# A change to a kernel

A Trainium2 kernel in raw Bass. Each change is traced through the code before it is run; then its result is given, and at the end why.

## The inputs

From the reference program:

~~~python
kernel_name = 'mk_conv_preact_d2_conv_nchw128_r2_6216d5'
~~~

The reference program's inputs, by name, type and shape:

~~~text
x: float32 [2, 64, 128, 128]
L0_conv_e0b0c1: float32 [64, 64, 3, 3]
L0_conv_e0b0c2: float32 [64, 64, 3, 3]
L0_conv_e0b1c1: float32 [64, 64, 3, 3]
L0_conv_e0b1c2: float32 [64, 64, 3, 3]
L0_conv_e1b0c1: float32 [64, 64, 3, 3]
L0_conv_e1b0c2: float32 [64, 64, 3, 3]
L0_conv_e1b0ds: float32 [64, 64, 1, 1]
L0_conv_e1b1c1: float32 [64, 64, 3, 3]
L0_conv_e1b1c2: float32 [64, 64, 3, 3]
L0_conv_e2b0c1: float32 [64, 64, 3, 3]
L0_conv_e2b0c2: float32 [64, 64, 3, 3]
L0_conv_e2b0ds: float32 [64, 64, 1, 1]
L0_conv_e2b1c1: float32 [64, 64, 3, 3]
L0_conv_e2b1c2: float32 [64, 64, 3, 3]
L0_conv_dec0w: float32 [64, 64, 2, 2]
L0_conv_dec1w: float32 [64, 64, 2, 2]
L1_conv_w_off: float32 [18, 64, 3, 3]
L1_conv_b_off: float32 [18]
L1_conv_w_def: float32 [64, 64, 3, 3]
~~~

## The kernel

This version passes the check below. Parts that the changes do not touch are left out, as marked.

~~~python
from contextlib import ExitStack
import numpy as np
import concourse.bass as bass
from concourse import mybir
F32 = mybir.dt.float32
BF16 = mybir.dt.bfloat16
I32 = mybir.dt.int32
ACT = mybir.ActivationFunctionType
ALU = mybir.AluOpType
AX = mybir.AxisListType
P = 128
BN_S = float(1.0 / np.sqrt(1.0 + 0.001))
IMAGES, CH, H0, W0 = 2, 64, 128, 128
BANK = 512
RING = 4
GN_EPS = 1e-5
BLOCKS = 4
K = 3
# ... lines 19 to 43 left out
PAIRED = ["e0b0c1", "e0b0c2", "e0b1c1", "e0b1c2"]
CONV3 = ["e1b0c1", "e1b0c2", "e1b1c1", "e1b1c2", "e2b0c1", "e2b0c2", "e2b1c1", "e2b1c2"]
W_AT = {name: n for n, name in enumerate(CONV3)}
TERMS = 4
V1, V2, V3, V4 = range(TERMS)
CHUNK = 8
PARTS_OF = 4
STEPS_OF = PARTS_OF * len(PAIRED)
# ... lines 52 to 55 left out
CHUNKS_OF = [[0, 1, 2, 3], [1, 2, 3, 0], [2, 1, 0, 3], [1, 2, 3, 0]]
MADE_IN = [[0, 1, 2, 3]] + CHUNKS_OF[:3]
def chunks_needed(i, chunk, ky):
    chunks = [chunk] + ([chunk - 1] if ky == 0 and chunk > 0 else []) + ([chunk + 1] if ky == 2 and chunk < PARTS_OF - 1 else [])
    return max(MADE_IN[i].index(c) + 1 for c in chunks)
def rows_by_need(i, chunk):
    edge = lambda ky: (ky == 0 and chunk == 0 and i > 0) or (ky == 2 and chunk == PARTS_OF - 1)
    return sorted(range(K), key=lambda ky: (edge(ky), chunks_needed(i, chunk, ky), ky != 1))
# ... lines 64 to 96 left out
def tiles_needed(prev, prev_level, step, level, stride):
    lo, hi = level.step * step * stride - 1, (level.step * (step + 1) - 1) * stride + 1
    rows = [r % prev_level.rows for r in range(lo, hi + 1) if stride == 1 or r < prev_level.rows]
    return 2 * max(ORDER[prev].index(r // prev_level.step) + 1 for r in rows)
# ... lines 101 to 114 left out
ACT_AT, ACT_TILES = {}, 0
for _n, _t in [("e1b0c1", 8), ("e1ds", 4), ("e1b1c1", 8), ("e2b0c1", 2), ("e2ds", 1),
               ("e2b1c1", 2), ("dec0", 4), ("dec1", 16), ("off", 8)]:
    ACT_AT[_n] = ACT_TILES
    ACT_TILES += _t
# ... lines 120 to 126 left out
def build(nc, x, w4, w3, wds, wdec, woff, boff, wdef, wtaps, gmat, ident, sel, rampc, selg, places, out):
    es = ExitStack()
    with es:
# ... lines 130 to 157 left out
        u4 = m("u4", [P, len(PAIRED), TERMS, K, CH])
# ... lines 159 to 167 left out
        stage = m("stage", [P, 2, 2, CHUNK, W0 + 2])
        tmp = Map(m.at)("tmp", [P, 4, BANK])
        mid = m("mid", [P, 2, 2, BANK])
        V_ROW = 4 * 2 * TERMS * PAIR_W
        low, turn, mids, high = Map(m.at), Map(m.at + V_HIGH * V_ROW), Map(m.at + V_HIGH * V_ROW), Map(m.at + V_ROWS * V_ROW)
        V = m("v", [P, V_HIGH + V_ROWS, 2, TERMS, PAIR_W])
# ... lines 174 to 214 left out
        g_x1 = m3("g_x1", [CH, BANK])
        g_out = m3("g_out", [CH, BANK])
        psum = E(nc.psum_tensor("psum", [P, 8, BANK], F32))
        TURN_BANK, STAT_BANK = RING, RING + 2
        def sem(name):
            return E(nc.semaphore(name))
        w_in = sem("w_in")
        c_in = sem("c_in")
        x_in = [sem(f"x_in{q}") for q in range(4)]
        raw_in = [sem(f"raw_in{q}") for q in range(2)]
        x1_out = sem("x1_out")
        pe_tiles = sem("pe_tiles")
        act_tiles = sem("act_tiles")
        dve_tiles = sem("dve_tiles")
        dve_step = sem("dve_step")
        stat_cols = sem("stat_cols")
        stat_sum = sem("stat_sum")
        var_ready = sem("var_ready")
        root_ready = sem("root_ready")
        cross_made = sem("cross_made")
        stats_in = sem("stats_in")
        rows_free = sem("rows_free")
        freed = sem("freed")
        raw_added = sem("raw_added")
        final_rows = sem("final_rows")
        borders = sem("borders")
        half_borders = sem("half_borders")
        turn_borders = sem("turn_borders")
        cleared = sem("cleared")
        w4_in = sem("w4_in")
        u_step = sem("u_step")
        u_made = sem("u_made")
        gn_ready = sem("gn_ready")
        normed = sem("normed")
        last_row = sem("last_row")
        v_made = [sem(f"v{v + 1}_made") for v in range(TERMS)]
        halo_top = sem("halo_top")
        halo_bottom = sem("halo_bottom")
        m2_made = sem("m2_made")
        m3_made = sem("m3_made")
        m2_copied = sem("m2_copied")
        minus_made = sem("minus_made")
        plus_made = sem("plus_made")
        odd_made = sem("odd_made")
        even_made = sem("even_made")
        odd_taken = sem("odd_taken")
        even_taken = sem("even_taken")
        x_relu = sem("x_relu")
        x_halo = sem("x_halo")
        turn_ready = sem("turn_ready")
        turn_done = sem("turn_done")
        turn_taken = sem("turn_taken")
        pm_out = [sem(f"pm_out{i}") for i in range(SLOTS)]
        off_ready = sem("off_ready")
        pool_step = sem("pool_step")
        off_split = sem("off_split")
        parts_out = [sem(f"parts_out{i}") for i in range(SLOTS)]
        pads_in = sem("pads_in")
        edge_dist = sem("edge_dist")
        edge_abs = sem("edge_abs")
        edge_hats = sem("edge_hats")
        edge_step = sem("edge_step")
        edge_step_dve = sem("edge_step_dve")
        edge_made = sem("edge_made")
        edge_taken = sem("edge_taken")
        val_cleared = sem("val_cleared")
        sel_in = sem("sel_in")
        offs_in = [sem(f"offs_in{i}") for i in range(2)]
        win_in = [sem(f"win_in{i}") for i in range(2)]
        x1_in = [sem(f"x1_in{i}") for i in range(2)]
        dist_made = sem("dist_made")
        dist_abs = sem("dist_abs")
# ... lines 287 to 313 left out
        g_stored = sem("g_stored")
        MARGIN_SEMS = [x1_out, *pm_out[0:2], *out_done, g_stored, *parts_out[0:2]]
        MARGIN, ONE = 16, 1
        ONE_SEMS = [final_rows, raw_added, g_hats, g_conv, g_sampled, g_abs, g_sum, g_taken]
        x1d = nc.dram_tensor("x1d", [IMAGES, CH, H0, W0], F32, kind="Internal").ap()
        pixd = nc.dram_tensor("pixd", [IMAGES, PADH, PHASES, QUADS, CH], F32, kind="Internal").ap()
        offd = nc.dram_tensor("offd", [IMAGES, ODD_AT, STRIPS + 2, PARTS * 2 * PS * HALF_W], BF16, kind="Internal").ap()
        RELU, IDENT = ACT.Relu, ACT.Identity
        def bank(b):
            return psum[:, b, :]
        def by_rows(ap, level):
            return ap.rearrange("p (r w) -> p r w", w=level.side)
        def band(t, level, slot, step):
            r0 = 1 + level.step * step
            return t[:, slot, r0:r0 + level.step, 1:1 + level.side]
        def eight_rows(t, n):
            r0 = 1 + 8 * (n % 2)
            return t[:, n // 2, r0:r0 + 8, 1:1 + HALF.side]
        def quarter(t, n):
            return t[:, n // 2, 1 + 16 * (n % 2):17 + 16 * (n % 2), 1:129]
        def v_rows(i, row, n):
            return V[:, V_AT[i] + 1 + row:V_AT[i] + 1 + row + n]
        def term(rows, v):
            at, sign = ((0, 2), (1, 2), (2, 1), (1, 3))[v], (-1, 1, -1, -1)[v]
            a, b = (rows[:, :, :, c:c + 2 * PAIR_W - 1:2] for c in at)
            return a, b, ALU.add if sign > 0 else ALU.subtract
        def pair_banks(n, odd):
            first = 4 * (n % 2) + (0 if odd else 2)
            return psum[:, first:first + 2, :]
        def pair_rows(n, odd):
            return pair_banks(n, odd).rearrange("p s (r j) -> p s r j", j=PAIR_W)
        def every_other(rows, odd):
            return rows[:, :, :, 1 + odd:1 + odd + 2 * PAIR_W - 1:2]
        def x_chunk(chunk, first=0, n=CHUNK):
            r0 = 1 + CHUNK * chunk + first
            return X[:, :, r0:r0 + n, :]
        def margins(eng):
            n = 0
            for b in range(IMAGES):
                for row, quad in ((0, 0), (HALO + H0, QUADS - 1)):
                    above = pixd[b, row:row + HALO].rearrange("r s q c -> (r s q c)").rearrange("(p f) -> p f", p=P)
                    eng.dma_start(above, zeros[:, 0:above.shape[1]]).then_inc(MARGIN_SEMS[n], MARGIN)
                    beside = pixd[b, HALO:HALO + H0, 2 * (quad == 0):2 * (quad == 0) + 2, quad, :]
                    eng.dma_start(beside, zeros[:, 0:2 * CH].rearrange("r (s c) -> r s c", c=CH)
                                  ).then_inc(MARGIN_SEMS[n + 1], MARGIN)
                    n += 2
                for strip in (0, STRIPS + 1):
                    eng.dma_start(offd[b, 0:OFFC, strip, :], zeros_b[0:OFFC]).then_inc(pads_in, 16)
        def settled(eng):
            eng.sem_inc(carried, 1)
        def general(eng, unit, end=None):
            eng.wait_ge(flag_set, 1)
            wanted = eng.value_load(flag[0:1, 0:1], min_val=0, max_val=1)
            with eng.If(wanted > 0):
                with eng.Fori(0, IMAGES) as b:
                    with eng.Fori(0, TILES8) as t:
                        for opar in range(2):
                            unit(b, t, opar, b * (2 * TILES8) + (2 * t + opar))
                if end is not None:
                    end()
        def group_taken(s, g):
            if g in ACT_GROUPS:
                return vals_act, (len(ACT_GROUPS) + 1) * s + (ACT_GROUPS.index(g) + 1)
            return vals_dve, len(DVE_GROUPS) * s + (DVE_GROUPS.index(g) + 1)
        def copy_group(j, g, copy):
            g0, g1 = GROUP_BLOCKS[g]
            at, w = 4 + 2 * (g % 2), PS * (g1 - g0)
            src = psum[:, at:at + 2, 0:TAPS * PS * COLS].rearrange("p h (m y) -> p h m y", y=COLS)[:, :, :, 0:w]
            dst = val[:, j, :, 1:1 + W0].rearrange("p m (h y) -> p h m y", y=HALF_W)[:, :, :, PS * g0:PS * g0 + w]
            return copy(dst, src)
        def dist_slot(j, n):
            return (UNITS * j + n) % 2
# ... lines 386 to 389 left out
        def _(sp):
# ... lines 391 to 398 left out
            def raw_rows(b, q):
                if q >= 2:
                    sp.wait_ge(raw_added, ONE + (b * 4 + q - 1))
                else:
                    sp.wait_ge(raw_added, ONE + (b * 4))
                    settled(sp)
                    sp.wait_ge(even_made, b * STEPS_OF + STEPS_OF)
# ... lines 406 to 415 left out
            def store_pixels(b, n):
                sp.wait_ge(turn_taken, b * 16 + (2 * n + 4))
# ... lines 418 to 477 left out
            def weights(b):
                sp.wait_ge(even_made, b * STEPS_OF + 3 * PARTS_OF)
# ... lines 480 to 538 left out
            sp.wait_ge(act_tiles, IMAGES * ACT_TILES + RING)
# ... lines 540 to 589 left out
                    with sp.Fori(0, CHUNKS) as y:
                        n = u * (TAPS * CHUNKS) + (k * CHUNKS + y)
                        sp.wait_ge(g_sampled, ONE + (n))
                        for phase in range(PHASES):
                            src = pixd[bass.ds(b, 1), bass.ds(YSTEP * y + HALO, YSTEP), phase, 1:1 + PATCHES, :]
                            sp.dma_start(g_rows[PATCHES * phase:PATCHES * (phase + 1)],
                                         src.rearrange("b r w c -> w (b r) c")).then_inc(g_rows_in, 16)
                sp.wait_ge(g_sum, ONE + (u + 1))
                sp.dma_start(rows(out), g_out[:].rearrange("c (i w) -> c i w", w=W0)).then_inc(g_stored, 16)
            sp.wait_ge(strip_sum, STRIPS + 1)
            sp.dma_start(g_sel[:], selg).then_inc(g_const, 16)
            sp.dma_start(g_wdef[:], wdef).then_inc(g_const, 16)
            def g_end():
                sp.wait_ge(g_stored, MARGIN + 16 * 2 * TILES8 * IMAGES)
            general(sp, g_unit, g_end)
            sp.wait_ge(g_const, 48)
        @block.tensor
        def _(pe):
            def evicted(b, layer, tiles):
                if layer in ACT_AT:
                    pe.wait_ge(act_tiles, b * ACT_TILES + (RING + ACT_AT[layer] + tiles))
                else:
                    pe.wait_ge(dve_tiles, b * DVE_TILES + (DVE_AT[layer] + tiles))
                settled(pe)
            def bank_free(b, at):
                if at < RING:
                    pe.wait_ge(act_tiles, b * ACT_TILES + (at + 1))
                    settled(pe)
                else:
                    layer, t = LAYER_OF[at - RING]
                    evicted(b, layer, t + 1)
            def rows_in(src, level, stride, loc, slot, step, tap):
                ky, kx = divmod(tap, K)
                r0, rows, side = level.step * step * stride + ky, level.step * stride, level.side * stride
                return src[CH * loc:CH * loc + CH, slot, r0:r0 + rows:stride, kx:kx + side:stride]
            def term_rows(b, i, chunk, v, ky):
                pe.wait_ge(v_made[v], b * STEPS_OF + (PARTS_OF * i + chunks_needed(i, chunk, ky)))
                if ky == 0 and chunk == 0:
                    pe.wait_ge(halo_top, b * len(PAIRED) + (i + 1))
                if ky == K - 1 and chunk == PARTS_OF - 1:
                    pe.wait_ge(halo_bottom, b * len(PAIRED) + (i + 1))
                settled(pe)
            def products(i, n, chunk, v, ky, odd, start, stop):
                at = V_AT[i] + CHUNK * chunk + ky
                for rg in range(2):
                    for cg in range(2):
                        half = slice(CH * rg, CH * rg + CH)
                        o = pair_banks(n, odd)[CH * cg:CH * cg + CH, rg].rearrange("p (r j) -> p r j", j=PAIR_W)
                        mm = pe.matmul(o, u4[half, i, v, ky, :], V[half, at:at + CHUNK, cg, v, :], start=start, stop=stop,
                                       skip_group_check=True)
                return mm
            def inner(b, i, p):
                n, chunk = PARTS_OF * i + p, CHUNKS_OF[i][p]
                kys = rows_by_need(i, chunk)
                for few in (kys[:2], kys[2:]):
                    for v, odd, taken, made in ((V2, True, odd_taken, m2_made), (V3, False, even_taken, m3_made)):
                        for ky in few:
                            if ky == kys[0]:
                                pe.wait_ge(taken, b * STEPS_OF + (n + 1))
                            term_rows(b, i, chunk, v, ky)
                            mm = products(i, n, chunk, v, ky, odd, ky == kys[0], ky == kys[2])
                        if ky == kys[2]:
                            mm.then_inc(made, 1)
            def outer(b, i, p):
                n, chunk = PARTS_OF * i + p, CHUNKS_OF[i][p]
                kys = rows_by_need(i, chunk)
                for v, odd, seed, made in ((V4, True, minus_made, odd_made), (V1, False, plus_made, even_made)):
                    pe.wait_ge(seed, b * STEPS_OF + (n + 1))
                    for ky in kys:
                        term_rows(b, i, chunk, v, ky)
                        mm = products(i, n, chunk, v, ky, odd, False, ky == kys[2])
                    mm.then_inc(made, 1)
            def paired(b, i):
# ... lines 663 to 665 left out
                for p in range(2, PARTS_OF):
                    inner(b, i, p)
                    outer(b, i, p - 1)
                outer(b, i, PARTS_OF - 1)
            def x_made(b, step):
                if step is None:
                    pe.wait_ge(x_relu, b * (2 * PARTS_OF) + 2 * PARTS_OF)
# ... lines 673 to 675 left out
                pe.wait_ge(x_relu, b * (2 * PARTS_OF) + (PARTS_OF + max(CHUNKS_OF[3].index(c) + 1 for c in chunks)))
# ... lines 677 to 679 left out
            def conv3(b, layer, src, src_level, level, prev, stride=1):
                for pos, step in enumerate(ORDER[layer]):
                    at = PE_AT[layer] + 2 * pos
                    if prev is None:
                        x_made(b, step)
                        pe.wait_ge(odd_taken, b * STEPS_OF + (STEPS_OF + 1))
                        pe.wait_ge(even_taken, b * STEPS_OF + (STEPS_OF + 1))
# ... lines 687 to 689 left out
                    if layer in DVE_AT and at + 1 - RING >= 0 and LAYER_OF[at + 1 - RING][0] != LAYER_OF[at - RING][0]:
                        bank_free(b, at)
                    for tap in range(TAPS):
                        for rg in range(2):
                            for cg in range(2):
                                slot = cg
                                o = psum[CH * cg:CH * cg + CH, (at + rg) % RING, 0:level.cols]
# ... lines 697 to 701 left out
            def shortcut(b, layer, src, level, which, prev):
                if level is QUART:
                    evicted(b, prev, TILES_OF[prev])
                    bank_free(b, PE_AT[layer])
                    o = bank(PE_AT[layer] % RING).rearrange("p (s r w) -> p s r w", s=2, w=level.side)
# ... lines 707 to 709 left out
                for t in range(4):
# ... lines 711 to 716 left out
                    pe.matmul(by_rows(bank(at % RING), level), wdss[:, which, :], rows, start=True,
                              stop=True).then_inc(pe_tiles, 1)
            def deconv0(b):
                evicted(b, "e2b1c2", 2)
                for u in range(4):
                    at = PE_AT["dec0"] + u
                    bank_free(b, at)
                    o = bank(at % RING).rearrange("p (s r w) -> p s r w", s=2, w=QUART.side)
                    pe.matmul(o, wdecs[:, 0, u, :], QX[:, :, 1:1 + QUART.rows, 1:1 + QUART.side], start=True,
                              stop=True).then_inc(pe_tiles, 1)
            def deconv1(b):
                pe.wait_ge(dve_tiles, b * DVE_TILES + (DVE_AT["dec0"] + 4))
                settled(pe)
                for n in range(4):
                    for u in range(4):
                        at = PE_AT["dec1"] + 4 * n + u
                        bank_free(b, at)
                        pe.matmul(by_rows(bank(at % RING), HALF), wdecs[:, 1, u, :], eight_rows(HX, n),
# ... lines 735 to 740 left out
            def offsets(b, batch):
# ... lines 742 to 745 left out
                for tap in range(TAPS):
# ... lines 747 to 749 left out
                    for rg in range(2):
                        for j in range(4):
                            o = psum[ODD_AT * j:ODD_AT * j + ODD_AT, (at + rg) % RING, :]
# ... lines 753 to 757 left out
            def turns(b, n):
                pe.wait_ge(turn_taken, b * 16 + (n + 1))
# ... lines 760 to 767 left out
            with pe.Fori(0, IMAGES) as b:
                group_sums(2 * b)
                pe.wait_ge(u_made, 1)
                pe.wait_ge(turn_taken, b * 16 + 2)
                pe.wait_ge(act_tiles, b * ACT_TILES + RING)
# ... lines 773 to 795 left out
            def distances(s, r, slot, count, n):
                j, ky = r % 2, n // K
                if n == 0 and r == 0:
                    pe.wait_ge(offs_in[slot], count)
# ... lines 800 to 803 left out
                lo = HALF_W * (PS * (r + 1) + 1 - ky)
# ... lines 805 to 816 left out
            def sample_group(s, j, count, g):
                if g == 0:
                    pe.wait_ge(win_in[j], count)
# ... lines 820 to 895 left out
            def weigh_taps(j, ks, twos, banks):
                for k in ks:
                    ky, kx = divmod(k, K)
                    for two in twos:
                        for b in range(IMAGES):
# ... lines 901 to 904 left out
                            if two == 0 and ky == 1:
# ... lines 906 to 910 left out
                            slot = 1 - j if two == 0 and ky == 0 else j
                            r0 = PS * k + (2 if two == 0 and ky == 0 else 0 if two == 0 else ky)
# ... lines 913 to 916 left out
            def strip_step(s, r, win_count, slot, count, last=False):
                for n in range(UNITS):
                    if not last:
                        distances(s + 1, (r + 1) % QUAD, slot, count, n)
# ... lines 921 to 938 left out
            pe.wait_ge(act_tiles, IMAGES * ACT_TILES + RING)
# ... lines 940 to 989 left out
        def _(act):
            def relu_rows(b, layer, dst, level):
                for pos, step in enumerate(ORDER[layer]):
                    for slot in range(2):
                        at = PE_AT[layer] + 2 * pos + slot
                        act.wait_ge(pe_tiles, b * PE_TILES + (at + 1))
                        src = by_rows(psum[:, at % RING, 0:level.cols], level)
# ... lines 997 to 1004 left out
                        ins.then_inc(act_tiles, 1)
            def shortcut_rows(b, layer, dst, level):
                if level is QUART:
                    act.wait_ge(pe_tiles, b * PE_TILES + (PE_AT[layer] + 1))
                    src = bank(PE_AT[layer] % RING).rearrange("p (s r w) -> p s r w", s=2, w=level.side)
                    act.activation(dst[:, :, 1:1 + level.rows, 1:1 + level.side], src, ACT.Copy,
                                   scale=BN_S).then_inc(act_tiles, 1)
                    return
                for t in range(4):
                    at = PE_AT[layer] + t
                    act.wait_ge(pe_tiles, b * PE_TILES + (at + 1))
                    act.activation(eight_rows(dst, t), by_rows(bank(at % RING), level),
                                   ACT.Copy, scale=BN_S).then_inc(act_tiles, 1)
            def relu_tmp(b, layer, tiles, scale):
                for t in range(tiles):
# ... lines 1020 to 1025 left out
                    act.activation(tmp[:, t % 4, :], bank(at % RING), RELU, scale=scale).then_inc(act_tiles, 1)
            def root(n):
                act.wait_ge(var_ready, n + 1)
                act.activation(gn[:, 6:7], gn[:, 5:6], ACT.Sqrt).then_inc(root_ready, 1)
            def load_x(b, q):
                act.wait_ge(rows_free, b * 4 + q + 1)
                act.wait_ge(x1_out, MARGIN + (b * 8 * 16))
                for loc in range(2):
                    r0 = 32 * (2 * (q // 2) + loc) + 16 * (q % 2)
                    src = x[bass.ds(b, 1), :, r0:r0 + 16, :].rearrange("b c r w -> (b c) r w")
                    act.dma_start(quarter(X, q)[CH * loc:CH * loc + CH], src).then_inc(x_in[q], 16)
            def take_offsets(b, n):
                at = PE_AT["off"] + n
                src, slot = bank(at % RING), n % SLOTS
                act.wait_ge(pe_tiles, b * PE_TILES + (at + 1))
                act.wait_ge(off_split, b * 8 + (n + 1))
                act.wait_ge(parts_out[slot], MARGIN + (b * 32 + 16 * (n // SLOTS)))
                by_half = src.rearrange("p (r h x) -> p r h x", h=2, x=HALF_W)
                act.activation(off32[:, slot, :].rearrange("p (h r x) -> p r h x", h=2, x=HALF_W), by_half, IDENT,
                               bias=boffs[:, 0:1])
                act.activation(offp[:, slot, 0, :].rearrange("p (h r x) -> p r h x", h=2, x=HALF_W), by_half, IDENT,
                               bias=boffs[:, 0:1])
                act.activation(offa[:], src, ACT.Abs, bias=boffs[:, 0:1]).then_inc(act_tiles, 1)
                act.wait_ge(act_tiles, b * ACT_TILES + (RING + ACT_AT["off"] + n + 1))
                act.activation(offa[:], offa[:], RELU, bias=boffs[:, 1:2],
                               accum_out=excess[:, bass.ds(b, 1), n:n + 1].rearrange("p b t -> p (b t)")).then_inc(excess_done, 1)
                act.wait_ge(excess_done, b * 8 + (n + 1))
            def take_turned(b, n):
                use, slot = n // 2, n // 2 % SLOTS
                if n % 2 == 0:
                    act.wait_ge(pm_out[slot], MARGIN + (b * 128 + 64 * (use // SLOTS)))
                act.wait_ge(turn_done, b * 16 + (n + 1))
                act.activation(turned[:, slot, n % 2, :], psum[:, TURN_BANK + n % 2, :], ACT.Copy).then_inc(turn_taken, 1)
            def copy_m2(b, n):
                act.wait_ge(m2_made, b * STEPS_OF + (n + 1))
                act.activation(mid[:, n % 2], pair_banks(n, True), ACT.Copy).then_inc(m2_copied, 1)
            def relu_stage(b, i, p):
                n = PARTS_OF * i + p
                if p >= 2:
                    act.wait_ge(v_made[V1], b * STEPS_OF + (PARTS_OF * (i + 1) + (p - 1)))
                for odd, made, taken in ((True, odd_made, odd_taken), (False, even_made, even_taken)):
                    act.wait_ge(made, b * STEPS_OF + (n + 1))
                    act.activation(every_other(stage[:, n % 2], odd), pair_rows(n, odd), RELU).then_inc(taken, 1)
            def relu_x(b, i, p):
                n = PARTS_OF * i + p
                act.wait_ge(odd_taken, b * STEPS_OF + (n + 3))
                act.wait_ge(even_taken, b * STEPS_OF + (n + 3))
                rows = x_chunk(CHUNKS_OF[i][p])[:, :, :, 1:1 + W0]
                act.activation(rows, rows, RELU).then_inc(x_relu, 1)
            def x_top(b):
                last = FULL.rows
                act.wait_ge(x_relu, b * (2 * PARTS_OF) + (PARTS_OF + CHUNKS_OF[3].index(PARTS_OF - 1) + 1))
                act.activation(X[CH:P, :, 0, 1:1 + W0], X[0:CH, :, last, 1:1 + W0], ACT.Copy)
                act.activation(X[0:CH, 1, 0, 1:1 + W0], X[CH:P, 0, last, 1:1 + W0], ACT.Copy).then_inc(x_halo, 1)
            def v_top(b, i):
# ... lines 1081 to 1087 stand in the diff
                    act.activation(to[CH:P, 0], of[0:CH, 1], ACT.Copy)
                else:
                    act.activation(to[CH:P], of[0:CH], ACT.Copy)
# ... lines 1091 to 1097 stand in the diff
                    act.activation(to[0:CH, 1], of[CH:P, 0], ACT.Copy)
                else:
                    act.activation(to[0:CH], of[CH:P], ACT.Copy)
                    act.activation(to[CH:P, 0], of[0:CH, 1], ACT.Copy)
                act.activation(to[CH:P, 1].rearrange("p v j -> p (v j)"), zeros[CH:P], ACT.Copy).then_inc(halo_bottom, 1)
            def norm1(b):
                act.wait_ge(gn_ready, b + 1)
                for chunk, first, n in ((3, 7, 1), (0, 0, 8), (1, 0, 8), (2, 0, 8), (3, 0, 7)):
                    rows = x_chunk(chunk, first, n)[:, :, :, 1:1 + W0]
                    act.activation(rows, rows, IDENT, bias=gn[:, 10:11], scale=gn[:, 9:10]).then_inc(normed, 1)
                    if chunk == 1:
                        v_top(b, 0)
            def paired(b, i):
                take = relu_x if i % 2 else relu_stage
                copy_m2(b, PARTS_OF * i)
                copy_m2(b, PARTS_OF * i + 1)
                v_bottom(b, i)
                if i > 0:
                    v_top(b, i)
                take(b, i, 0)
                for p in range(2, PARTS_OF):
                    copy_m2(b, PARTS_OF * i + p)
                    take(b, i, p - 1)
                take(b, i, PARTS_OF - 1)
            act.dma_start(w4s[:], w4).then_inc(w4_in, 16)
            act.nop().then_inc(act_tiles, RING)
            act.nop().then_inc(odd_taken, 2)
            act.nop().then_inc(even_taken, 2)
            act.wait_ge(zeros_set, 1)
            act.nop().then_inc(turn_taken, 2)
            act.wait_ge(c_in, 4 * 16)
            def image(b, last):
                root(2 * b)
                act.wait_ge(borders, 1)
# ... lines 1132 to 1158 left out
            act.nop().then_inc(act_tiles, 1)
# ... lines 1160 to 1239 left out
        def _(dve):
# ... lines 1241 to 1261 left out
            def add_relu_rows(b, layer, dst, level):
                s = S_AT[layer]
                if layer in SHORTCUT:
                    ds = SHORTCUT[layer]
                    dve.wait_ge(act_tiles, b * ACT_TILES + (RING + ACT_AT[ds] + TILES_OF[ds]))
                    settled(dve)
                for pos, step in enumerate(ORDER[layer]):
                    for slot in range(2):
                        at = PE_AT[layer] + 2 * pos + slot
                        dve.wait_ge(pe_tiles, b * PE_TILES + (at + 1))
                        rows = band(dst, level, slot, step)
                        src = by_rows(psum[:, at % RING, 0:level.cols], level)
# ... lines 1274 to 1289 left out
                dve.tensor_copy(gn[:, 0:1], mv[:, 0:1]).then_inc(stat_cols, 1)
                dve.wait_ge(stat_sum, 4 * b + (2 * j + 1))
                dve.tensor_copy(gn[:, 2:3], psum[:, STAT_BANK, 0:1]).then_inc(dve_step, 1)
                step(2)
                dve.tensor_tensor(gn[:, 1:2], mv[:, 0:1], gn[:, 2:3], ALU.subtract).then_inc(dve_step, 1)
                step(3)
                dve.scalar_tensor_tensor(out=gn[:, 4:5], in0=gn[:, 1:2], scalar=gn[:, 1:2], in1=mv[:, 1:2], op0=ALU.mult,
                                         op1=ALU.add).then_inc(stat_cols, 1)
                dve.wait_ge(stat_sum, 4 * b + (2 * j + 2))
                dve.tensor_scalar(gn[:, 5:6], psum[:, STAT_BANK, 1:2], GN_EPS, None, ALU.add).then_inc(var_ready, 1)
                dve.wait_ge(root_ready, 2 * b + (j + 1))
                dve.reciprocal(gn[:, 7:8], gn[:, 6:7]).then_inc(dve_step, 1)
                step(4)
                dve.scalar_tensor_tensor(out=gn[:, 8:9], in0=gn[:, 7:8], scalar=gn[:, 7:8], in1=gn[:, 5:6], op0=ALU.mult,
                                         op1=ALU.mult).then_inc(dve_step, 1)
                step(5)
                dve.tensor_scalar(gn[:, 8:9], gn[:, 8:9], -0.5, 1.5, ALU.mult, ALU.add).then_inc(dve_step, 1)
                step(6)
                dve.tensor_tensor(gn[:, 9:10], gn[:, 7:8], gn[:, 8:9], ALU.mult).then_inc(dve_step, 1)
                step(7)
                settled(dve)
                if j == 0:
                    dve.scalar_tensor_tensor(out=gn[:, 10:11], in0=gn[:, 2:3], scalar=-1.0, in1=gn[:, 9:10], op0=ALU.mult,
                                             op1=ALU.mult).then_inc(gn_ready, 1)
            def terms(b, i, pos, vs):
                chunk = MADE_IN[i][pos]
                first = PARTS_OF * i + pos
                rows, n = CHUNK * chunk, CHUNK
                if i == 0 and chunk == PARTS_OF - 1:
                    n = CHUNK - 1
                if i % 2:
                    src = stage[:, (first - PARTS_OF) % 2]
                else:
                    src = x_chunk(chunk, 0, n)
                for v in vs:
                    a, c, op = term(src, v)
                    dst = v_rows(i, rows, n)[:, :, :, v, :].rearrange("p r s j -> p s r j")
                    dve.tensor_tensor(dst, a, c, op).then_inc(v_made[v], 1)
            def inner_terms(b, i, pos):
                if i == 0:
                    dve.wait_ge(normed, 5 * b + (pos + 2))
                elif i % 2:
                    if i == 1 and pos == 0:
                        for s in range(SLOTS):
                            dve.wait_ge(parts_out[s], MARGIN + (b * 32))
                            dve.wait_ge(pm_out[s], MARGIN + (b * 128))
                        dve.wait_ge(off_split, b * 8 + SLOTS)
                    dve.wait_ge(odd_taken, b * STEPS_OF + (PARTS_OF * (i - 1) + pos + 3))
                    dve.wait_ge(even_taken, b * STEPS_OF + (PARTS_OF * (i - 1) + pos + 3))
                else:
# ... lines 1340 to 1346 stand in the diff
                dve.wait_ge(act_tiles, b * ACT_TILES + RING)
                settled(dve)
                src = x_chunk(PARTS_OF - 1, CHUNK - 1, 1)
                for v in range(TERMS):
                    a, c, op = term(src, v)
                    dst = v_rows(0, FULL.rows - 1, 1)[:, :, :, v, :].rearrange("p r s j -> p s r j")
                    dve.tensor_tensor(dst, a, c, op).then_inc(last_row, 1)
            def sums(b, i, p):
                n = PARTS_OF * i + p
                dve.wait_ge(m2_copied, b * STEPS_OF + (n + 1))
                dve.wait_ge(m3_made, b * STEPS_OF + (n + 1))
                m2, m3 = mid[:, n % 2], pair_banks(n, False)
                dve.tensor_tensor(pair_banks(n, True), m2, m3, ALU.subtract).then_inc(minus_made, 1)
                dve.tensor_tensor(m3, m2, m3, ALU.add).then_inc(plus_made, 1)
            def add_rows(b, i, p):
                n = PARTS_OF * i + p
                rows = x_chunk(CHUNKS_OF[i][p])
                for odd, made, taken in ((True, odd_made, odd_taken), (False, even_made, even_taken)):
                    dve.wait_ge(made, b * STEPS_OF + (n + 1))
                    x_half = every_other(rows, odd)
                    dve.tensor_tensor(x_half, pair_rows(n, odd), x_half, ALU.add).then_inc(taken, 1)
            def paired(b, i):
                if i == 0:
                    last_rows(b)
                    inner_terms(b, 0, 0)
                    inner_terms(b, 0, 1)
                    outer_terms(b, 0, 0)
                    inner_terms(b, 0, 2)
                    sums(b, 0, 0)
                    outer_terms(b, 0, 1)
                    inner_terms(b, 0, 3)
                    sums(b, 0, 1)
                    outer_terms(b, 0, 2)
                    inner_terms(b, 1, 0)
                    outer_terms(b, 0, 3)
                else:
                    sums(b, i, 0)
                    outer_terms(b, i, 3)
# ... lines 1385 to 1389 left out
                for p in range(2, PARTS_OF):
# ... lines 1391 to 1393 left out
                    if i < 3:
                        outer_terms(b, i + 1, p - 2)
                        inner_terms(b, i + 1, p - 1)
                if i % 2:
                    add_rows(b, i, PARTS_OF - 1)
                if i < 3:
                    outer_terms(b, i + 1, PARTS_OF - 2)
                    inner_terms(b, i + 1, PARTS_OF - 1)
            def conv_terms():
                dve.wait_ge(w4_in, 16)
                g = [w4s[:, :, kx:TAPS:K, :] for kx in range(K)]
                u = [u4[:, :, v, :, :] for v in range(TERMS)]
                dve.tensor_scalar(u[V1], g[0], BN_S, None, ALU.mult)
                dve.tensor_scalar(u[V4], g[2], -BN_S, None, ALU.mult)
                dve.tensor_tensor(u[V2], g[0], g[2], ALU.add).then_inc(u_step, 1)
                dve.wait_ge(u_step, 1)
                dve.tensor_tensor(u[V3], u[V2], g[1], ALU.subtract).then_inc(u_step, 1)
                dve.wait_ge(u_step, 2)
                dve.tensor_tensor(u[V2], u[V2], g[1], ALU.add).then_inc(u_step, 1)
                dve.wait_ge(u_step, 3)
                for i in range(len(PAIRED)):
                    ins = dve.tensor_scalar(u4[:, i, V2:V4], u4[:, i, V2:V4], 0.5 * BN_S, None, ALU.mult)
# ... lines 1416 to 1423 left out
            def norm2(b):
                s = S_AT["norm2"]
                for pos, (slot, step) in enumerate(NORM2):
# ... lines 1427 to 1434 left out
                    if pos in (5, 8, 13, 15):
                        first = 4 * (5, 8, 13, 15).index(pos)
# ... lines 1437 to 1439 left out
                        dve.wait_ge(dve_tiles, b * DVE_TILES + (DVE_AT["norm2"] + pos + 1))
                        dve.sem_inc(rows_free, 1)
            def dec0_rows(b):
                for u in range(4):
                    k, l = divmod(u, 2)
                    dve.wait_ge(act_tiles, b * ACT_TILES + (RING + ACT_AT["dec0"] + u + 1))
# ... lines 1446 to 1461 left out
            def dec1_rows(b):
                dve.wait_ge(raw_added, ONE + (4 * b + 4))
                settled(dve)
                for n in range(4):
                    for u in range(4):
                        k, l = divmod(u, 2)
                        dve.wait_ge(act_tiles, b * ACT_TILES + (RING + ACT_AT["dec1"] + 4 * n + u + 1))
# ... lines 1469 to 1502 left out
            dve.wait_ge(act_tiles, IMAGES * ACT_TILES + RING + 1)
# ... lines 1504 to 1560 left out
            for j in range(2):
                for kx in range(K - 1):
                    lo = kx * (TAP_PITCH + 1) + BANK
                    for ky in range(K):
                        at_ = lo + K * TAP_PITCH * ky
# ... lines 1566 to 1589 left out
                    def step(n):
                        dve.wait_ge(g_step, tap * G_STEPS + n)
                    dve.wait_ge(g_abs, ONE + (2 * tap + 2))
                    dve.tensor_scalar(g_hat_x[:], g_hat_x[:], 1.0, 1.0, ALU.min, ALU.subtract).then_inc(g_step, 1)
                    step(1)
                    settled(dve)
                    with dve.Fori(0, CHUNKS) as y:
                        for r in range(YSTEP):
                            ins = dve.tensor_scalar(g_t[:, r, :], g_y[:], float(r), None, ALU.subtract)
                        ins.then_inc(g_step, 1)
                        step(5 * y + 2)
                        dve.scalar_tensor_tensor(out=g_t[:], in0=g_t[:], scalar=-1.0, in1=g_t[:], op0=ALU.mult,
                                                 op1=ALU.max).then_inc(g_step, 1)
                        step(5 * y + 3)
                        dve.tensor_scalar(g_t[:], g_t[:], 1.0, 1.0, ALU.min, ALU.subtract).then_inc(g_step, 1)
                        dve.tensor_scalar(g_y[:], g_y[:], float(YSTEP), None, ALU.subtract).then_inc(g_step, 1)
                        step(5 * y + 5)
                        dve.wait_ge(g_sampled, ONE + (tap * CHUNKS + y))
                        for r in range(YSTEP):
                            ins = dve.tensor_tensor(g_hat[:, r, :], g_t[:, r, :], g_hat_x[:], ALU.mult)
                        ins.then_inc(g_hats, 1)
                        dve.wait_ge(g_hats, ONE + (tap * CHUNKS + y + 1))
                        dve.nop().then_inc(g_step, 1)
                    dve.wait_ge(g_sampled, ONE + (tap * CHUNKS + CHUNKS))
                    dve.wait_ge(g_conv, ONE + (tap))
                    dve.tensor_copy(g_val[:], psum[0:CH, 2, :]).then_inc(g_taken, 1)
                dve.wait_ge(g_conv, ONE + (u * TAPS + TAPS))
                dve.wait_ge(g_x1_in, u * 16 + 16)
                dve.wait_ge(g_stored, MARGIN + (u * 16))
                dve.tensor_tensor(g_out[:], psum[0:CH, 3, :], g_x1[:], ALU.add).then_inc(g_sum, 1)
            dve.wait_ge(strip_sum, STRIPS + 1)
            general(dve, g_unit)
        @block.gpsimd
        def _(pool):
# ... lines 1624 to 1629 stand in the diff
                for n, edge in enumerate((t[:, :, :, 0:pads + 1:pads], t[0:CH, 0, 0, 1:pads],
                                          t[half:P, 1, t.shape[2] - 1, 1:pads])):
                    pool.memset(edge, 0.0).then_inc(cleared, 1)
# ... lines 1633 to 1638 stand in the diff
                    clear(b, k, t)
                pool.nop().then_inc(half_borders, 1)
                pool.wait_ge(pe_tiles, b * PE_TILES + PE_AT["off"])
                pool.wait_ge(raw_added, ONE + (4 * b + 4))
                settled(pool)
                clear(b, 4, T)
                pool.nop().then_inc(turn_borders, 1)
                for n in range(8):
                    u, slot = n % 2, n % SLOTS
                    pool.wait_ge(act_tiles, b * ACT_TILES + (RING + ACT_AT["off"] + n + 1))
                    def step(k):
                        pool.wait_ge(pool_step, b * 24 + (3 * n + k))
                        settled(pool)
                    pool.tensor_tensor(offr[:, u, :], off32[:, slot, :], offp[:, slot, 0, :], ALU.subtract).then_inc(pool_step, 1)
                    step(1)
                    pool.tensor_copy(offp[:, slot, 1, :], offr[:, u, :]).then_inc(pool_step, 1)
                    step(2)
                    pool.tensor_tensor(offp[:, slot, 2, :], offr[:, u, :], offp[:, slot, 1, :], ALU.subtract).then_inc(pool_step, 1)
                    step(3)
                    pool.nop().then_inc(off_split, 1)
            pool.wait_ge(strip_sum, STRIPS + 1)
            pool.memset(g_zero[:], 0.0)
            pool.memset(g_nought[:], 0.0).then_inc(g_const, 16)
    return nc
W_CHUNKS = [(0, 4), (4, 8)]
W_DMAS = len(W_CHUNKS) + 2
def selectors():
    s = np.zeros((P, TAPS, 2, 2, WIN * WIN), np.float32)
    wy = np.concatenate([np.repeat(np.arange(WIN), n) for _, _, n in WIN_PARTS])
    wx = np.concatenate([np.tile(PHASES * (quad - 1) + HALO + phase + np.arange(n), WIN) for quad, phase, n in WIN_PARTS])
    for k in range(TAPS):
        ky, kx = divmod(k, K)
        for h in range(2):
# ... lines 1672 to 1676 left out
        s[CONST_AT + 1 + ky, k, 1] = 1.0
# ... lines 1678 to 1680 left out
def ramps():
# ... lines 1682 to 1684 left out
    for ky in range(K):
        r[1 + ky] = ((np.arange(rows) + ky - 1) % PS)[:, None]
# ... lines 1687 to 1694 left out
def column_selectors():
    s = np.zeros((BC_K, TAPS, 2, P), np.float32)
    for k in range(TAPS):
        ky, kx = divmod(k, K)
# ... lines 1699 to 1704 left out
        s[BC_K - 1, k, 1] = ky - 1
# ... lines 1706 to 1728 left out
        for which in range(2):
# ... lines 1730 to 1759 left out
~~~

## The check

Each version is built for the chip and then run in the instruction-level simulator with its race detector on. The run must end, and the outputs must be finite and agree with the reference within bounds. A version can fail by a data race, a semaphore race, a deadlock, NaN or inf, wrong values, a read of memory that it has not written, or a refusal by the build. The simulator fills memory that was never written with NaN and refuses most reads of bytes that still belong to an earlier tile.

## Change 1, to the kernel above

~~~diff
--- before.py
+++ after.py
@@ -1081,7 +1081,8 @@
                 if i == 0:
                     act.wait_ge(last_row, 4 * b + 4)
                 else:
-                    act.wait_ge(v_made[V1], b * STEPS_OF + (PARTS_OF * i + MADE_IN[i].index(PARTS_OF - 1) + 1))
+                    for v in (V3, V1):
+                        act.wait_ge(v_made[v], b * STEPS_OF + (PARTS_OF * i + MADE_IN[i].index(PARTS_OF - 1) + 1))
                 to, of = v_rows(i, -1, 1)[:, 0], v_rows(i, FULL.rows - 1, 1)[:, 0]
                 if i % 2:
                     act.activation(to[:, 1], of[:, 0], ACT.Copy)
@@ -1091,7 +1092,8 @@
                     act.activation(to[0:CH, 1], of[CH:P, 0], ACT.Copy)
                 act.activation(to[0:CH, 0].rearrange("p v j -> p (v j)"), zeros[0:CH], ACT.Copy).then_inc(halo_top, 1)
             def v_bottom(b, i):
-                act.wait_ge(v_made[V1], b * STEPS_OF + (PARTS_OF * i + MADE_IN[i].index(0) + 1))
+                for v in (V3, V1):
+                    act.wait_ge(v_made[v], b * STEPS_OF + (PARTS_OF * i + MADE_IN[i].index(0) + 1))
                 to, of = v_rows(i, FULL.rows, 1)[:, 0], v_rows(i, 0, 1)[:, 0]
                 if i % 2:
                     act.activation(to[:, 0], of[:, 1], ACT.Copy)
@@ -1340,7 +1342,8 @@
                     dve.wait_ge(x_relu, b * (2 * PARTS_OF) + (pos + 1))
                 terms(b, i, pos, (V2, V3))
             def outer_terms(b, i, pos):
-                terms(b, i, pos, (V4, V1))
+                if i % 2:
+                    terms(b, i, pos, (V4, V1))
             def last_rows(b):
                 dve.wait_ge(normed, 5 * b + 1)
                 dve.wait_ge(turn_taken, b * 16 + 2)
@@ -1624,6 +1627,20 @@
             pool.memset(zeros_b[:], 0.0)
             pool.memset(zeros[:], 0.0).then_inc(zeros_set, 1)
             pool.nop().then_inc(off_split, SLOTS)
+            def outer_terms(b, i, pos):
+                chunk = MADE_IN[i][pos]
+                n = CHUNK - 1 if i == 0 and chunk == PARTS_OF - 1 else CHUNK
+                if i == 0:
+                    if pos == 0:
+                        pool.wait_ge(turn_taken, b * 16 + 2)
+                        pool.wait_ge(act_tiles, b * ACT_TILES + RING)
+                    pool.wait_ge(normed, 5 * b + (pos + 2))
+                else:
+                    pool.wait_ge(x_relu, b * (2 * PARTS_OF) + (pos + 1))
+                for v in (V4, V1):
+                    a, c, op = term(x_chunk(chunk, 0, n), v)
+                    dst = v_rows(i, CHUNK * chunk, n)[:, :, :, v, :].rearrange("p r s j -> p s r j")
+                    pool.tensor_tensor(dst, a, c, op).then_inc(v_made[v], 1)
             CLEARS = 3 * 5
             def clear(b, k, t):
                 pads, half = t.shape[3] - 1, P - CH
@@ -1633,6 +1650,9 @@
                     pool.wait_ge(cleared, b * CLEARS + (3 * k + n + 1))
                     settled(pool)
             with pool.Fori(0, IMAGES) as b:
+                for i in (0, 2):
+                    for pos in range(PARTS_OF):
+                        outer_terms(b, i, pos)
                 pool.wait_ge(even_made, b * STEPS_OF + 3 * PARTS_OF)
                 settled(pool)
                 for k, t in enumerate((HX, HT, QX, QT)):
~~~

### Trace

1. Hunks in order.
 - `v_top`: for i > 0 the ACT wait becomes two, on `v_made[V3]` and `v_made[V1]`.
 - `v_bottom`: the same pair of waits, for every i.
 - DVE `outer_terms`: `terms(b, i, pos, (V4, V1))` runs only for odd i.
 - Pool: a new `outer_terms` reads X chunks, writes V terms V4 and V1, and increments `v_made[V4]` and `v_made[V1]`; it waits on `turn_taken`, `act_tiles`, `normed`, `x_relu`.
 - Pool image loop: calls it for i = 0 and 2, four positions each, before the border clears.

2. Legality. Pool's `tensor_tensor(dst, a, c, op)` has X and V as operands, and both are `m(...)` maps in SBUF, not `psum`. The Trainium skill bars GpSimd from PSUM, and subtract is an elementwise op. For i = 0, chunk 3, n = 7, so the rows are 24..30. Row 31 comes from `last_rows` with `FULL.rows - 1`. The slice agrees with DVE's `terms`. This closes.

3. Does ACT still see all four terms before its halo copies? Previously V1 was DVE's last term in a position, so it covered V2 and V3. Now DVE makes V2 and V3, and Pool makes V4 then V1. The wait on V3 covers V2, since DVE issues V2 then V3 and its queue is strict FIFO with a completion increment on each. V1 follows V4 on Pool, and each core handles its own partitions in order, so V1's increment from all cores comes after V4's work. For i = 0, `v_top` waits `last_row >= 4*b + 4`, all four terms of the last row, still DVE. The copies are covered if the counts mean what they say.

4. Do the counts balance? Per image, `v_made[V1]` gets 4 from Pool (i = 0), 4 from DVE (i = 1), 4 from Pool (i = 2), 4 from DVE (i = 3): 16 = STEPS_OF. Totals agree. A value such as 3 means Pool's position 2 only if no DVE increment of i = 1 can come before it. That order used to be DVE's program order and now has to come from waits.

5. Boundary i = 0 to i = 1, image 0. In DVE's `paired(b, 0)` the outer calls for i = 0 are now empty. The loop's p = 2 trip reaches `outer_terms(b, i + 1, p - 2)`, which is (1, 0): it increments V4 and V1. What precedes it on DVE?
 - `inner_terms(b, 1, 0)` waits `odd_taken` and `even_taken` >= 0 + 0 + 3. The initial nops gave 2, so this is `relu_stage(0, 0)` done.
 - That relu waits `odd_made` and `even_made` >= 1, from PE `outer(b, 0, 0)`.
 - `outer(b, 0, 0)` uses chunk 0. With `MADE_IN[0] = [0, 1, 2, 3]`, `chunks_needed` is 1 for ky = 0 and 1, and max(1, 2) = 2 for ky = 2. So it waits V4 and V1 >= 2.
 Therefore DVE's (1, 0) increments are ordered only behind Pool's positions 0 and 1.

6. Could another wait order Pool's positions 2 and 3 ahead of it?
 - `sums` waits `m2_copied` and `m3_made`. Inner products use V2 and V3, which are DVE's; no V1 or V4 is involved.
 - ACT `v_bottom(b, 0)` waits V1 >= `MADE_IN[0].index(0) + 1` = 1. `v_top(b, 0)` waits `last_row`. Neither reaches 3 or 4.
 - `relu_stage(0, 2)` waits V1 >= 4 + 1 = 5, but it comes after `relu_stage(0, 0)`, so it does not hold back (1, 0).
 - Pool's own positions 2 and 3 wait `normed >= 4` and `>= 5`; `normed` tells nothing about Pool's completion.
 DVE lines 1385 to 1389 and 1391 to 1393 are left out; from the shape of the passing code nothing there needed to wait for DVE's own terms, and no hunk alters them. So Pool's increments for (0, 2) and (0, 3) and DVE's for (1, 0) on `v_made[V1]` and `v_made[V4]` are unordered.

7. What wait can the wrong increment meet? PE `outer(b, 0, 1)`, chunk 1, ky = 2 needs chunk 2, so it waits V4 and V1 >= 3. With Pool at 2, DVE's (1, 0) makes 3. PE would then read V rows of chunk 2 that Pool has not written. The intended increment is Pool's (0, 2). Is the schedule closed by the PE queue? PE runs `outer(b, 0, 1)` after `inner(b, 0, 2)`, and DVE's (1, 0) needs at most `outer(b, 0, 0)` and inner products; nothing requires `outer(b, 0, 1)` first. The same holds for the wait >= 4 in `outer(b, 0, 2)`.
 Likewise `relu_stage(0, 2)`, waiting for 5 to free a stage slot, expects four from Pool and one from DVE, while three and two also make 5: DVE's (1, 1) needs `odd_taken >= 4`, which needs `outer(b, 0, 1)` at V1 >= 3 only.

8. Boundary i = 1 to 2. Pool's (2, 0) waits `x_relu >= 1`, from `relu_x(1, 0)`, which waits `odd_taken >= 7`, that is the row additions of step 4. In `paired(b, 1)` DVE calls `outer_terms(b, 1, 3)` near the start, before any `add_rows`. DVE's increments of i = 1 thus precede Pool's of i = 2 in order.

9. Boundary i = 2 to 3. DVE's (3, 0) needs `relu_stage(2, 0)`. ACT's `paired(b, 2)` calls `v_bottom(b, 2)` before `take(b, 2, 0)`, and it waits V1 >= 8 + `[1, 2, 3, 0].index(0)` + 1 = 12. That is all four of Pool's. Here a wait orders the two engines, and i = 0 differs only because its `index(0)` is 0. Between images, Pool's `normed >= 5*b + 2` at b = 1 lies after DVE's i = 3 of image 0 through the norm chain.

10. Remaining places. Pool's loop cannot starve others by order: its i = 2 waits are on ACT's `x_relu`, and the off-split part of the loop comes later in the image. No cycle is seen. Pool's write of the V region at b = 1 waits `turn_taken` and `act_tiles` as `last_rows` does; overlays on that memory are in left-out lines and are not judged.

11. Weighing. The count scheme on `v_made[V1]` and `v_made[V4]` breaks at the i = 0 to i = 1 hand-over: two engines increment with no order between them, and PE's `>= 3` can be met by either. It does not depend on slow timing for a detector that reasons about order; the actual data may well come out right, since Pool starts early. The consequent read of unwritten V rows is a secondary, schedule-dependent fault. The forecast is a semaphore race on `v_made`, first met in image 0.

Verdict before the run: it fails with a semaphore race (chance of passing: 10 in 100).

### Result

The version failed with a semaphore race.

~~~text
SemaphoreRace: DVE (I-9884) increments semaphore 136:v4_made from 4 to 5 and is not ordered after PE (I-2037)'s wait for it >= 3, which can be met by Pool (I-11250) (incremented it to 3) and also by this update: on hardware the wait may pass after either.
~~~

## Trying a fix

Steps 5 to 7 found it: DVE's (1, 0) increment takes `v4_made` from 4 to 5 unordered against PE's wait for 3, met by Pool. DVE must wait for every earlier Pool increment of V4 and V1 before position 0; the same wait serves i = 3.

~~~diff
--- before.py
+++ after.py
@@ -1344,4 +1344,7 @@
             def outer_terms(b, i, pos):
                 if i % 2:
+                    if pos == 0:
+                        for v in (V4, V1):
+                            dve.wait_ge(v_made[v], b * STEPS_OF + PARTS_OF * i)
                     terms(b, i, pos, (V4, V1))
             def last_rows(b):
~~~

The waits ask for 4 and 12 per image, so each DVE increment follows all those that a smaller wait counts. `add_rows` also comes after Pool's reads of X. No cycle shows: Pool's positions need only `normed` or `x_relu`, both reached before the new waits. The remaining risk is Pool's V writes in image 1 over memory shared through left-out lines, which the first fault may have hidden. Chance of passing: 80 in 100.

The patched version passed the check.

The run confirms that the two waits clear the race with V4 and V1 still on Pool; the patched version was not run on a chip. They cure the fault but give up overlap: DVE's (1, 0) now waits for Pool's position 3. "DVE must wait" holds while both engines raise the same semaphore and no other wait already orders DVE behind Pool's increments, as one does at i = 3; separate semaphores per engine could also keep the counts apart, but whether the writes to V would then still be ordered rests on left-out lines. "Pool's positions need only `normed` or `x_relu`" omits `turn_taken` and `act_tiles` at (0, 0).

## Why change 1 failed

Where all increments are equal, as here, an increment that a wait did not count is safe only when ordered after the wait, or after the increments that the wait counted; equal totals give neither. In the original kernel DVE alone made all the terms, so program order on its FIFO queue supplied the second.

A chip could be harmed: by the code, PE could read V rows of chunk 2 before Pool writes them.

The trace in hindsight. The forecast was right, and steps 5 to 7 decided it. The second suspect of step 7, `relu_stage(0, 2)` waiting for 5, keeps its wait in the patched version; the new DVE waits put all four of Pool's increments before DVE's first, so only the intended five can meet it. Step 6 guessed at left-out DVE lines; the result agrees with it. Step 2 on where `m(...)` lies, step 9 between images and step 10 on overlays also lean on lines not printed.

To carry over. When part of a producer's work moves to another engine but keeps the same counting semaphore, check at each hand-over that every increment which a wait does not count is ordered after that wait, or after the increments that the wait counted; matching totals do not show that.
